# Filter part: x1 image loads and output stores cut into thirds, and the corner moves issued from the scalar engine's queue

A Trainium2 kernel in raw Bass, reviewed for correctness before it was run.

## The reference

~~~python
import numpy as np
import jax
import jax.numpy as jnp
def _softmax(x, axis=-1):
    return jax.nn.softmax(x, axis=axis)
def _gelu(x):
    return jax.nn.gelu(x, approximate=True)
def _silu(x):
    return jax.nn.silu(x)
def _sigmoid(x):
    return jax.nn.sigmoid(x)
def _layernorm(x, axis=-1, eps=1e-05):
    m = jnp.mean(x, axis=axis, keepdims=True)
    v = jnp.var(x, axis=axis, keepdims=True)
    return (x - m) / jnp.sqrt(v + eps)
def _scatter_add(tgt, idx, src, axis=0):
    return tgt.at[idx].add(src)
def _segment_sum(src, seg, n):
    return jax.ops.segment_sum(src, seg, n)
kernel_name = 'mk_conv_preact_d2_conv_nchw64_r2_ae7098'
def setup_inputs(seed: int=0):
    np.random.seed(seed)
    _w = jnp.asarray
    def _rec_inputs():
        import jax
        import jax.numpy as jnp
        _gk = jax.random.key(seed)
        x = -0.0001329 + 0.9999 * jax.random.normal(jax.random.fold_in(_gk, 1), (32, 32, 96, 96), jnp.float32)
        return x
    x = _rec_inputs()
    def _L0_conv_setup():
        import jax, jax.numpy as jnp
        import numpy as np
        from jax import lax
        E, K = (6, 3)
        def _dwconv(x, w, b):
            y = lax.conv_general_dilated(x, w, window_strides=(1, 1), padding=[(1, 1), (1, 1)], dimension_numbers=('NCHW', 'OIHW', 'NCHW'), feature_group_count=w.shape[0])
            return y + b[None, :, None, None]
        def _gate(x, fc0_w, fc0_b, fc1_w, fc1_b):
            pooled = jnp.max(x, axis=(2, 3)) + jnp.mean(x, axis=(2, 3))
            g = jax.nn.leaky_relu(pooled @ fc1_w.T + fc1_b, 0.2)
            noise = jax.nn.softplus(pooled @ fc0_w.T + fc0_b)
            nz = (noise - noise.mean(axis=1, keepdims=True)) / jnp.std(noise, axis=1, ddof=1, keepdims=True)
            _, idx = lax.top_k(g + nz, K)
            b_rows = jnp.arange(g.shape[0])[:, None]
            mask = jnp.zeros_like(g).at[b_rows, idx].set(1.0)
            logits = jnp.where(mask > 0, g, -jnp.inf)
            return jax.nn.softmax(logits, axis=1)
        key = jax.random.key(seed)
        ks = jax.random.split(key, 9)
        B, C, H, W = (32, 32, 96, 96)
        return {'x': jax.random.normal(ks[0], (B, C, H, W), jnp.float32), 'fc0_w': jax.random.normal(ks[1], (E, C), jnp.float32) * 0.1, 'fc0_b': jax.random.normal(ks[2], (E,), jnp.float32) * 0.1, 'fc1_w': jax.random.normal(ks[3], (E, C), jnp.float32) * 0.1, 'fc1_b': jax.random.normal(ks[4], (E,), jnp.float32) * 0.1, 'w1': jax.random.normal(ks[5], (E, C, 1, 3, 3), jnp.float32) * 0.1, 'b1': jax.random.normal(ks[6], (E, C), jnp.float32) * 0.1, 'w2': jax.random.normal(ks[7], (E, C, 1, 3, 3), jnp.float32) * 0.1, 'b2': jax.random.normal(ks[8], (E, C), jnp.float32) * 0.1}
    _L0_conv_all = _L0_conv_setup()
    _L0_conv_in = {k: v for k, v in _L0_conv_all.items() if k in ('fc0_w', 'fc0_b', 'fc1_w', 'fc1_b', 'w1', 'b1', 'w2', 'b2')}
    del _L0_conv_all
    def _L1_conv_setup():
        import jax, jax.numpy as jnp
        import numpy as np
        P = 8
        def _forward(x, w_in, dw_k, fft_filter, w_out):
            b, c, H, W = x.shape
            x = jnp.einsum('oc,bchw->bohw', w_in, x)
            C2 = x.shape[1]
            xp = x.reshape(b, C2, H // P, P, W // P, P).transpose(0, 1, 2, 4, 3, 5)
            xf = jnp.fft.rfft2(xp.astype(jnp.float32)) * fft_filter
            xp = jnp.fft.irfft2(xf, s=(P, P))
            x = xp.transpose(0, 1, 2, 4, 3, 5).reshape(b, C2, H, W)
            y = jax.lax.conv_general_dilated(x, dw_k, window_strides=(1, 1), padding='SAME', dimension_numbers=('NCHW', 'OIHW', 'NCHW'), feature_group_count=C2)
            hid = C2 // 2
            x1, x2 = (y[:, :hid], y[:, hid:])
            g = jax.nn.gelu(x1, approximate=False) * x2
            return jnp.einsum('oc,bchw->bohw', w_out, g)
        key = jax.random.key(seed)
        k1, k2, k3, k4 = jax.random.split(key, 4)
        dim, hidden = (32, 85)
        h2 = hidden * 2
        x = jax.random.normal(k1, (4, dim, 128, 128), dtype=jnp.float32)
        w_in = jax.random.normal(k2, (h2, dim), dtype=jnp.float32) * 0.02
        dw_k = jax.random.normal(k3, (h2, 1, 3, 3), dtype=jnp.float32) * 0.02
        fft_filter = jnp.ones((h2, 1, 1, P, P // 2 + 1), dtype=jnp.float32)
        w_out = jax.random.normal(k4, (dim, hidden), dtype=jnp.float32) * 0.02
        return {'x': x, 'w_in': w_in, 'dw_k': dw_k, 'fft_filter': fft_filter, 'w_out': w_out}
    _L1_conv_all = _L1_conv_setup()
    _L1_conv_in = {k: v for k, v in _L1_conv_all.items() if k in ('w_in', 'dw_k', 'fft_filter', 'w_out')}
    del _L1_conv_all
    return {'x': x, 'L0_conv_fc0_w': _L0_conv_in['fc0_w'], 'L0_conv_fc0_b': _L0_conv_in['fc0_b'], 'L0_conv_fc1_w': _L0_conv_in['fc1_w'], 'L0_conv_fc1_b': _L0_conv_in['fc1_b'], 'L0_conv_w1': _L0_conv_in['w1'], 'L0_conv_b1': _L0_conv_in['b1'], 'L0_conv_w2': _L0_conv_in['w2'], 'L0_conv_b2': _L0_conv_in['b2'], 'L1_conv_w_in': _L1_conv_in['w_in'], 'L1_conv_dw_k': _L1_conv_in['dw_k'], 'L1_conv_fft_filter': _L1_conv_in['fft_filter'], 'L1_conv_w_out': _L1_conv_in['w_out']}
def reference(x, L0_conv_fc0_w, L0_conv_fc0_b, L0_conv_fc1_w, L0_conv_fc1_b, L0_conv_w1, L0_conv_b1, L0_conv_w2, L0_conv_b2, L1_conv_w_in, L1_conv_dw_k, L1_conv_fft_filter, L1_conv_w_out):
    import jax
    import jax.numpy as jnp
    def _L0_conv_ref(x, fc0_w, fc0_b, fc1_w, fc1_b, w1, b1, w2, b2):
        import jax, jax.numpy as jnp
        import numpy as np
        from jax import lax
        E, K = (6, 3)
        def _dwconv(x, w, b):
            y = lax.conv_general_dilated(x, w, window_strides=(1, 1), padding=[(1, 1), (1, 1)], dimension_numbers=('NCHW', 'OIHW', 'NCHW'), feature_group_count=w.shape[0])
            return y + b[None, :, None, None]
        def _gate(x, fc0_w, fc0_b, fc1_w, fc1_b):
            pooled = jnp.max(x, axis=(2, 3)) + jnp.mean(x, axis=(2, 3))
            g = jax.nn.leaky_relu(pooled @ fc1_w.T + fc1_b, 0.2)
            noise = jax.nn.softplus(pooled @ fc0_w.T + fc0_b)
            nz = (noise - noise.mean(axis=1, keepdims=True)) / jnp.std(noise, axis=1, ddof=1, keepdims=True)
            _, idx = lax.top_k(g + nz, K)
            b_rows = jnp.arange(g.shape[0])[:, None]
            mask = jnp.zeros_like(g).at[b_rows, idx].set(1.0)
            logits = jnp.where(mask > 0, g, -jnp.inf)
            return jax.nn.softmax(logits, axis=1)
        cof = _gate(x, fc0_w, fc0_b, fc1_w, fc1_b)
        out = jnp.zeros_like(x)
        for e in range(E):
            h = _dwconv(x, w1[e], b1[e])
            h = jax.nn.relu(h)
            h = _dwconv(h, w2[e], b2[e])
            out = out + cof[:, e][:, None, None, None] * h
        return out
    def _L1_conv_ref(x, w_in, dw_k, fft_filter, w_out):
        import jax, jax.numpy as jnp
        import numpy as np
        P = 8
        def _forward(x, w_in, dw_k, fft_filter, w_out):
            b, c, H, W = x.shape
            x = jnp.einsum('oc,bchw->bohw', w_in, x)
            C2 = x.shape[1]
            xp = x.reshape(b, C2, H // P, P, W // P, P).transpose(0, 1, 2, 4, 3, 5)
            xf = jnp.fft.rfft2(xp.astype(jnp.float32)) * fft_filter
            xp = jnp.fft.irfft2(xf, s=(P, P))
            x = xp.transpose(0, 1, 2, 4, 3, 5).reshape(b, C2, H, W)
            y = jax.lax.conv_general_dilated(x, dw_k, window_strides=(1, 1), padding='SAME', dimension_numbers=('NCHW', 'OIHW', 'NCHW'), feature_group_count=C2)
            hid = C2 // 2
            x1, x2 = (y[:, :hid], y[:, hid:])
            g = jax.nn.gelu(x1, approximate=False) * x2
            return jnp.einsum('oc,bchw->bohw', w_out, g)
        return _forward(x, w_in, dw_k, fft_filter, w_out)
    def _gn(v, G=32, eps=1e-05):
        B_, C_, H_, W_ = v.shape
        g = v.reshape(B_, G, C_ // G, H_, W_)
        m = jnp.mean(g, axis=(2, 3, 4), keepdims=True)
        s = jnp.var(g, axis=(2, 3, 4), keepdims=True)
        return ((g - m) / jnp.sqrt(s + eps)).reshape(v.shape)
    def _ln_c(v, eps=1e-06):
        m = jnp.mean(v, axis=1, keepdims=True)
        s = jnp.var(v, axis=1, keepdims=True)
        return (v - m) / jnp.sqrt(s + eps)
    def _ln_t(v, eps=1e-05):
        m = jnp.mean(v, axis=-1, keepdims=True)
        s = jnp.var(v, axis=-1, keepdims=True)
        return (v - m) / jnp.sqrt(s + eps)
    def _to_tokens(v):
        B_, C_, H_, W_ = v.shape
        return v.reshape(B_, C_, H_ * W_).transpose(0, 2, 1)
    def _from_tokens(t, like):
        B_, C_, H_, W_ = like.shape
        return t.transpose(0, 2, 1).reshape(B_, C_, H_, W_)
    x = x + _L0_conv_ref(_gn(x), L0_conv_fc0_w, L0_conv_fc0_b, L0_conv_fc1_w, L0_conv_fc1_b, L0_conv_w1, L0_conv_b1, L0_conv_w2, L0_conv_b2)
    x = x + _L1_conv_ref(_gn(x), L1_conv_w_in, L1_conv_dw_k, L1_conv_fft_filter, L1_conv_w_out)
    return x
_drawn_inputs = setup_inputs
def setup_inputs(seed=0):
    import zlib
    import numpy as np
    out = dict(_drawn_inputs(seed))
    spreads = {'L1_conv_fft_filter': (1.0, 0.6)}
    factors = {'L0_conv_fc0_w': 4.745,
     'L0_conv_fc1_b': 8.0,
     'L0_conv_b1': 4.307,
     'L1_conv_w_in': 8.0,
     'L1_conv_dw_k': 8.0,
     'L1_conv_w_out': 8.0}
    for name, (base, spread) in spreads.items():
        noise = np.random.default_rng([zlib.crc32(name.encode()), seed]).standard_normal(out[name].shape)
        drawn = base * np.exp(spread * noise) if base else spread * noise
        out[name] = jnp.asarray(drawn.astype(out[name].dtype))
    for name, factor in factors.items():
        out[name] = (out[name] * factor).astype(out[name].dtype)
    return out
~~~

## The kernel before

This version passed the check below.

Parts that the change does not touch are left out, as marked.

~~~python
from contextlib import ExitStack
import numpy as np
import concourse.bass as bass
from concourse import mybir
F32 = mybir.dt.float32
I32 = mybir.dt.int32
ALU = mybir.AluOpType
ACT = mybir.ActivationFunctionType
AX = mybir.AxisListType
P = 128
B, C, H, W = 32, 32, 96, 96
E, K = 6, 3
IMG = P // C
G = B // IMG
PX = H * W
WP = W + 2
TAPS = [(dy, dx) for dy in range(3) for dx in range(3)]
NT = len(TAPS)
GN_EPS = 1e-5
NBLK = 3
RO = H // NBLK
RH = RO + 2
RI = RO + 4
Q = 4
J = C // Q
GB = 2
NGRP = B // GB
NSET = B * J
GJ = GB * J
KX = 3 * RI
# ... lines 31 to 33 left out
XF = C * NBLK * WP
NXIN = 2
JH = J // 2
# ... lines 37 to 58 left out
def constant_rows():
# ... lines 60 to 73 left out
    return np.tile(v.reshape(12, 1, NBLK * WP), (1, C, 1)).reshape(12, XF).astype(np.float32)
# ... lines 75 to 80 left out
GATE = ["msum", "mean", "d", "dsum", "dd", "dv", "vsum", "veps", "mx",
# ... lines 82 to 87 left out
NG = len(GATE)
NORM = ["msum", "mean", "d", "dd", "dv", "vsum", "veps", "rstd", "nmr"]
NN = len(NORM)
def experts_part(nc, x, fc0_w, fc0_b, fc1_w, fc1_b, w1, b1, w2, b2, x1, norm2):
# ... lines 92 to 98 left out
    tri_c = inl(np.tile(np.tril(np.ones((E, E)), -1).reshape(1, E, E), (GB, 1, 1)), "lower_first")
    slot_c = inl(np.tile(np.arange(E).reshape(1, E), (GB, 1)), "numbers")
    tab2 = nc.dram_tensor("conv2_tables", [E * RH, T2W], F32, kind="Internal")
    xv = x.rearrange("b (f j) (k r) w -> b f r (j k) w", f=Q, k=NBLK)
    x1v = x1.ap().rearrange("g (b f j) (k r w) -> (g b) f r (j k) w", b=IMG, f=Q, k=NBLK, r=RO)
    n2v = norm2.ap().rearrange("g (b f j) t -> (g b) j f t", b=IMG, f=Q)
    with ExitStack() as ctx:
        def sb(name, shape, dt=F32):
            return ctx.enter_context(nc.sbuf_tensor(name, shape, dt))
        def sem(name):
            return ctx.enter_context(nc.semaphore(name))
# ... lines 110 to 152 left out
        ps1 = ctx.enter_context(nc.psum_tensor("ps1", [P, 4, 512], F32))
        ps2 = ctx.enter_context(nc.psum_tensor("ps2", [P, 2, 512], F32))
        pgA = ctx.enter_context(nc.psum_tensor("pgA", [P, 512], F32))
        pgB = ctx.enter_context(nc.psum_tensor("pgB", [P, 512], F32))
# ... lines 157 to 159 left out
        NUN = NU1 + NU2
# ... lines 161 to 167 left out
        s_tw = sem("tables2_stored")
        s_xr = [sem(f"x_image_loaded{i}") for i in range(4)]
        s_st = [sem(f"x1_stored{i}") for i in range(4)]
        s_xi = [sem(f"x_rows_ready{i}") for i in range(NXIN)]
# ... lines 172 to 193 left out
        PEG = ["moments", "logits", "rows", "scale", "bias"]
        pe_at = lambda g, name: g * len(PEG) + PEG.index(name) + 1
        NCONST = 4 + E
        NGC = 6 + GB * (2 * Q + 2)
# ... lines 198 to 215 left out
        def _(sp):
# ... lines 217 to 231 left out
            def load_image(n):
# ... lines 233 to 236 left out
                for f in range(Q):
                    sp.dma_start(xres[s][RO * f:RO * f + RO, :, :].rearrange("p j (k w) -> p (j k) w", k=NBLK),
                                 xv[n, f]).then_inc(s_xr[s], 16)
            def store_image(n):
                s = n % 4
                sp.wait_ge(s_ev, (n + 1) * J)
                for f in range(Q):
                    sp.dma_start(x1v[n, f], xres[s][RO * f:RO * f + RO, :, :].rearrange("p j (k w) -> p (j k) w", k=NBLK)
                                 ).then_inc(s_st[s], 16)
            def load_taps2(n):
# ... lines 247 to 307 left out
        def _(pool):
            MS = nc.gpsimd.memset
# ... lines 310 to 315 left out
            last.then_inc(s_set, 1)
            pool.wait_ge(s_tpe, NUN)
            MS(xin[1][:, :], 0.0).then_inc(s_set, 1)
            def power(g):
                pool.wait_ge(s_gd, gate_at(g, "veps"))
                nc.gpsimd.tensor_tensor(rstd, veps, mhalf[:, :], ALU.pow).then_inc(s_gq, 1)
            def istd_(g):
                pool.wait_ge(s_gd, gate_at(g, "var"))
                nc.gpsimd.tensor_tensor(istd, var, mhalf[0:GB, 0:1], ALU.pow).then_inc(s_gq, 1)
            def norm_power(g):
                pool.wait_ge(s_nd, norm_at(g, "veps"))
                nc.gpsimd.tensor_tensor(ns[:, 2, :], ns[:, 6, :], mhalf[:, :], ALU.pow).then_inc(s_nq, 1)
            def taps1(n):
                pool.wait_ge(s_gd, gate_at(n // GB, "esi"))
                if n == 0:
                    pool.wait_ge(s_ta, NU1 // 2 + 1)
                    pool.wait_ge(s_td, NU1 // 2)
                es = [pool.value_load(esi[n // GB % 2][n % GB:n % GB + 1, s:s + 1], min_val=0, max_val=E - 1)
                      for s in range(K)]
                scale = rs[n // GB % 2][0:K1, n % GB, :].rearrange("p (f j) -> p f j", f=Q)
                for h in range(2):
                    if n > 0:
                        pool.wait_ge(s_c1, ((n - 1) * J + (h + 1) * JH) * 2)
                    for s in range(K):
                        nc.gpsimd.tensor_tensor(
# ... lines 341 to 358 left out
        def _(act):
            A = nc.scalar.activation
            def gate_noise(g):
                act.wait_ge(s_gd, gate_at(g, "nabs"))
                A(ex[:, 0:E], na[:, 0:E], ACT.Exp).then_inc(s_ga, 1)
                act.wait_ge(s_ga, 3 * g + 1)
                A(ln[:, 0:E], ex[:, 0:E], ACT.Ln, bias=1.0).then_inc(s_ga, 1)
            def gate_softmax(g):
                act.wait_ge(s_gd, gate_at(g, "nmax"))
                A(cexp, gsel, ACT.Exp, bias=nmax).then_inc(s_ga, 1)
            def relu(T, h):
                p, n = 2 * T + h, T // J
                if T % J == 0 and h == 0:
                    act.wait_ge(s_gd, gate_at(n // GB, "sc"))
                if h == 0 and T >= 3:
                    act.wait_ge(s_c2, T - 2)
                act.wait_ge(s_c1, p + 1)
                A(hid[T % 3][0:M1, 2 * h:2 * h + 2, :, 1:1 + W],
                  ps1[0:M1, 2 * h:2 * h + 2, 0:NBLK * W].rearrange("p c (k w) -> p c k w", k=NBLK),
                  ACT.Relu, scale=sc[n // GB % 2][0:M1, n % GB:n % GB + 1]).then_inc(s_rl, 1)
            gdma = lambda o, i: act.dma_start(o, i).then_inc(s_gc, 16)
            with nc.allow_non_contiguous_dma(reason="small gate tables, once"):
                gdma(ident[:, :], eye_c.ap())
# ... lines 382 to 393 left out
            for v in range(0, NUN, 2):
                act.wait_ge(s_tpe, v + 1)
                copy_table(nc.scalar.copy, v).then_inc(s_ta, 1)
            gate_noise(0)
            gate_softmax(0)
            act.wait_ge(s_set, NSET0)
            relu(0, 0)
            relu(0, 1)
            for T in range(NSET):
                g, u = T // GJ, T % GJ
                if T + 1 < NSET:
                    relu(T + 1, 0)
                    relu(T + 1, 1)
                if g + 1 < NGRP and u == 7:
                    gate_noise(g + 1)
                if g + 1 < NGRP and u == 9:
                    gate_softmax(g + 1)
        @block.tensor
        def _(pe):
            MM = nc.tensor.matmul
# ... lines 414 to 507 left out
            for T in range(NSET):
# ... lines 509 to 511 left out
                if g + 1 < NGRP:
# ... lines 513 to 519 left out
                    if u == 11:
                        biases(g + 1)
                if g > 0 and u == 3:
                    norm_moments(g - 1)
                conv2(T)
            norm_moments(NGRP - 1)
        @block.vector
        def _(dve):
            TS, TT, STT = nc.vector.tensor_scalar, nc.vector.tensor_tensor, nc.vector.scalar_tensor_tensor
            RED, TC = nc.vector.tensor_reduce, nc.vector.tensor_copy
            by_row = lambda t: t.rearrange("p (f r) -> p f r", f=Q)
            spread_q = lambda t: t.unsqueeze(2).broadcast_to([GJ, Q, RO])
            def x_stats(n, a, e):
                dve.wait_ge(s_xr[n % 4], (n // 4 + 1) * 16 * Q)
                if n >= GB and a == 0 and n % GB == 0:
                    dve.wait_ge(s_gp, pe_at(n // GB - 1, "moments"))
                o = n % GB * J
# ... lines 537 to 654 left out
            def x1_aggr(T):
                g = T // GJ
                dve.wait_ge(s_b1, T + 1)
                if g >= 2 and T % GJ == 0:
                    dve.wait_ge(s_np, g - 1)
                nc.vector.bn_aggr(sm1[g % 2][:, T % GJ, :], bn1[:, T % 2, :]).then_inc(s_a1, 1)
# ... lines 661 to 677 left out
            for T in range(NSET):
# ... lines 679 to 705 left out
                if T >= 2:
                    x1_aggr(T - 2)
                if g > 0 and u == 3:
                    norm_moments(g - 1)
                if g > 0 and u == 4:
                    norm_rows(g - 1)
            x1_bn(NSET - 1)
# ... lines 713 to 716 left out
HID = 85
H2 = 2 * HID
T8 = 8
SR = T8
NS = H // SR
NPAIR = W // (2 * T8)
SPX = SR * W
NF = T8 // 2 + 1
NPR = W // T8
NPC = (H // T8) * NPR
NQUAD = 4
NPQ = NPC // NQUAD
PXQ = PX // NQUAD
NV = T8 * T8
NT4 = 44
NCH = 2 * NT4
NCOL = 2 * NCH
NTAPC = NV + 4 * T8 + 4
NPAIRC = NTAPC // 2
SETS = [3, 3, 3, 3, 3, 3, 2, 2]
NSETS = len(SETS)
CUT = [sum(SETS[:s]) for s in range(NSETS + 1)]
SLOTS = max(SETS)
PADR = NPR + 1
PATCHPAD = PADR * PADR
RUN = 4 * SLOTS * PATCHPAD
EDGE = PADR + 1
WSTEP = 4
NW = NPQ // WSTEP
SIDE_SHIFT = [-PADR, PADR, -1, 1]
CORNER_SHIFT = [-PADR - 1, PADR - 1, -PADR + 1, PADR + 1]
# ... lines 748 to 756 left out
def tap_columns():
    cas = cas_table()
    a = np.zeros((NT, NTAPC, T8 * T8))
    def put(q, tap, r, c):
        if 0 <= r < T8 and 0 <= c < T8:
            a[tap, q] = cas[:, :, r * T8 + c].reshape(-1) / (T8 * T8)
    for k, (dy, dx) in enumerate(TAPS):
# ... lines 764 to 766 left out
        for m in range(T8):
            q = NV + m
            if dy == 0:
                put(q, k, T8 - 1, m + dx - 1)
# ... lines 771 to 774 left out
            if dx == 2:
                put(q + 3 * T8, k, m + dy - 1, 0)
        q = NV + 4 * T8
        if (dy, dx) == (0, 0):
            put(q, k, T8 - 1, T8 - 1)
# ... lines 780 to 786 left out
def cas_twice():
    c = cas_table().reshape(T8 * T8, T8 * T8).T
    return np.tile(c, (2, 2)).astype(np.float32)
def filter_spread():
# ... lines 791 to 801 left out
    return np.tile(s.reshape(T8 * NF, T8 * T8), (1, 2)).astype(np.float32)
def border_select():
# ... lines 804 to 811 left out
    return np.tile(s.reshape(NV, NV), (2, 1)).astype(np.float32)
def filter_part(nc, x1, norm2, w_in, dw_k, filt, w_out, out):
# ... lines 814 to 818 left out
    eye_c = inl(np.tile(np.eye(NV), (2, 1)), "eye2")
    x1v = x1.ap().rearrange("g (b c) (q t) -> (g b) q c t", b=IMG, q=NQUAD)
    n2v = norm2.ap().rearrange("g (b c) t -> c (g b) t", b=IMG)
    ov = out.rearrange("n c (q h) w -> n q c (h w)", q=NQUAD)
    with ExitStack() as ctx:
        def sb(name, shape):
            return ctx.enter_context(nc.sbuf_tensor(name, shape, F32))
        def sem(name):
            return ctx.enter_context(nc.semaphore(name))
        tbl = sb("channel_tables", [P, NCH, 2 * NV])
        U = sb("hidden_patches", [P, NCH, NPC])
        gt = sb("gated", [P, NT4, NPC])
        be = [sb(f"border{i}", [P, RUN + 2 * EDGE]) for i in range(2)]
        bd = [sb(f"neighbours{i}", [P, RUN]) for i in range(2)]
        ct = [sb(f"channels_first{i}", [P, 2 * 512]) for i in range(2)]
        gl = [sb(f"gelu{i}", [P, SLOTS * NPC]) for i in range(2)]
        xr = [sb(f"x1_image{i}", [P, PXQ]) for i in range(2)]
        xn = sb("x1_normed", [P, PXQ])
        ident = sb("ident2", [P, NV])
        sel = sb("select", [P, NV])
        wi = sb("w_in_t", [P, NCOL])
        wo = sb("w_out_t", [P, 2, C])
        nrm = sb("norm_scale_bias", [P, B, 2])
        ps = ctx.enter_context(nc.psum_tensor("ps", [P, 8, 512], F32))
        NA = NPAIRC - 1
        ta = [gt[0:NT].rearrange("p a b -> p (a b)")[:, 0:NA * P], gl[0][0:NT, 0:P]]
        mid = U.rearrange("p a b -> p (a b)")[:, 0:NPAIRC * NCOL].rearrange("p (j c) -> p j c", c=NCOL)
        cas_s, fh, w_nat = xn[:, 0:P], xn[:, P:P + NCOL], xn[:, 512:512 + H2]
        k_nat, kT = xn[0:NT, 768:768 + H2], xn[0:NT, 1024:1024 + NCOL]
        fT, spr = xn[0:T8 * NF, 1280:1280 + H2], xn[0:T8 * NF, 1536:1536 + P]
        s_c = sem("tables_loaded")
        s_nw = sem("norm_loaded")
        s_ow = sem("w_out_loaded")
        s_z = sem("zeroed")
        s_k = sem("weights_sorted")
        s_f = sem("filter_spread")
        s_fe = sem("filter_copied")
        s_a = sem("taps_done")
        s_ae = sem("taps_filtered")
        s_x = sem("pixels_done")
        s_xe = [sem(f"pixels_copied{i}") for i in range(2)]
        s_xr = [sem(f"x1_loaded{i}") for i in range(2)]
        s_os = [sem(f"out_stored{i}") for i in range(2)]
        s_xn = sem("x1_normed")
        s_w = sem("w_in_done")
        s_we = [sem(f"w_in_copied{i}") for i in range(2)]
        s_p = sem("border_done")
        s_pe = [sem(f"border_copied{i}") for i in range(2)]
        s_b = [sem(f"neighbours_moved{i}") for i in range(2)]
        s_bc = [sem(f"corners_moved{i}") for i in range(2)]
        s_h = sem("hidden_own_done")
        s_y = sem("hidden_done")
        s_g = sem("gelu_done")
        s_m = sem("gated_done")
        s_t = sem("transposed")
        s_te = [sem(f"transposed_copied{i}") for i in range(2)]
        s_wo = sem("w_out_done")
        s_r = sem("residual_added")
        block = ctx.enter_context(nc.Block())
        NMOVE = 4
        NG = NPAIRC // 2
        GX = ([(slice(2 * j, 2 * (j + min(5, 32 - j)) - 1, 2), j, min(5, 32 - j)) for j in range(0, 32, 5)]
              + [(slice(NV + a, NV + a + 49, 16), 32 + 4 * a, 4) for a in range(4)] + [(slice(NV + 4, NV + 21, 16), 48, 2)])
        NGX = len(GX)
        def need(eng, s, value):
            if value > 0:
                eng.wait_ge(s, value)
        def half(h):
            return slice(NV * h, NV * h + NV)
        def table_columns(e, h):
            cols, _j, _n = GX[e]
            step = h if cols.step == 2 else 8 * h
            return tbl[:, :, cols.start + step:cols.stop + step:cols.step].rearrange("p c q -> p q c")
        def sorted_channels(copy, to, frm):
            for h in range(2):
                for odd in range(2):
                    first, n = channels_at(h, odd)
                    o = to[:, NCH * h:NCH * h + NCH].rearrange("p (y t) -> p y t", y=2)[:, :, odd:odd + 2 * n - 1:2]
                    last = copy(o, frm.rearrange("p (y t) -> p y t", y=2)[:, :, first:first + 2 * n - 1:2])
            return last
        def patches_of(v):
            return v // 3, 4 * (v % 3)
        @block.sync
        def _(sp):
            cdma = lambda o, i: sp.dma_start(o, i).then_inc(s_c, 16)
            def load(n):
                b = n % 2
                need(sp, s_os[b], n // 2 * 16 * NQUAD)
                for q in range(NQUAD):
                    sp.dma_start(xr[b][C * q:C * q + C, :], x1v[n, q]).then_inc(s_xr[b], 16)
            def store(n):
                b = n % 2
                sp.wait_ge(s_r, (n + 1) * NW)
                for q in range(NQUAD):
                    sp.dma_start(ov[n, q], xr[b][C * q:C * q + C, :]).then_inc(s_os[b], 16)
            def move(S):
                b = S % 2
                sp.wait_ge(s_pe[0], S + 1)
                sp.wait_ge(s_pe[1], S + 1)
                need(sp, s_y, 2 * (S - 1))
                for a in range(4):
                    f = EDGE + SIDE_SHIFT[a]
                    sp.dma_start(bd[b][a:P:8, :], be[b][a:P:8, f:f + RUN]).then_inc(s_b[b], 16)
            with nc.allow_non_contiguous_dma(reason="small weight tables, once"):
                cdma(fT, filt.rearrange("o a b u v -> (a b u v) o"))
                cdma(spr, spread_c.ap())
                cdma(k_nat, dw_k.rearrange("o a u v -> (a u v) o"))
                cdma(ta[0], taps_c.ap()[:, 0:NA * P])
                cdma(ta[1], taps_c.ap()[:, NA * P:NPAIRC * P])
                cdma(cas_s, cas_c.ap())
                for q in range(NQUAD):
                    cdma(w_nat[C * q:C * q + C, :], w_in.rearrange("o c -> c o"))
                load(0)
                for q in range(NQUAD):
                    sp.dma_start(nrm[C * q:C * q + C, :, :], n2v).then_inc(s_nw, 16)
                sp.wait_ge(s_z, 1)
                for odd in range(2):
                    for x in range(2):
                        out_half = x ^ odd
                        g = NT4 * out_half
                        n = min(NT4, HID - g)
                        sp.dma_start(wo[NV * x:NV * x + n, odd, :], w_out.rearrange("c o -> o c")[g:g + n, :]).then_inc(s_ow, 16)
            sp.dma_start(sel[:, :], select_c.ap()).then_inc(s_ow, 16)
            sp.dma_start(ident[:, :], eye_c.ap()).then_inc(s_ow, 16)
            load(1)
            for k in range(B):
                for s in range(NSETS):
                    move(NSETS * k + s)
                    if s == 1 and k > 0:
                        store(k - 1)
                    if s == 4 and k > 0 and k + 1 < B:
                        load(k + 1)
            store(B - 1)
            for b in range(2):
                sp.wait_ge(s_os[b], B // 2 * 16 * NQUAD)
        @block.gpsimd
        def _(pool):
            MS = nc.gpsimd.memset
            MS(kT, 0.0)
            MS(wi[:, :], 0.0)
            MS(ct[0][:, :], 0.0)
            MS(ct[1][:, :], 0.0)
            MS(wo[:, :, :], 0.0).then_inc(s_z, 1)
            pool.wait_ge(s_z, 1)
            pool.wait_ge(s_c, 16 * 10)
            sorted_channels(nc.gpsimd.tensor_copy, kT, k_nat)
            sorted_channels(nc.gpsimd.tensor_copy, wi, w_nat).then_inc(s_k, 1)
            for i in range(2):
                MS(be[i][:, :], 0.0)
                MS(bd[i][:, :], 0.0)
            MS(tbl[:, :, NV:2 * NV], 0.0).then_inc(s_z, 1)
            pool.wait_ge(s_nw, 16 * NQUAD)
            pool.wait_ge(s_x, 2 * NGX)
            def move_corners(S):
                b = S % 2
                pool.wait_ge(s_pe[0], S + 1)
                pool.wait_ge(s_pe[1], S + 1)
                need(pool, s_y, 2 * (S - 1))
                for j in range(4):
                    f, r = EDGE + CORNER_SHIFT[j], 8 * j + 4
                    pool.dma_start(bd[b][r:P:NV, :], be[b][r:P:NV, f:f + RUN]).then_inc(s_bc[b], 16)
            for k in range(B):
                pool.wait_ge(s_xr[k % 2], (k // 2 + 1) * 16 * NQUAD)
                need(pool, s_w, 2 * NW * k)
                o = xn.rearrange("p (k c r w) -> p k c r w", k=3, r=T8, c=NPR)
                i = xr[k % 2].rearrange("p (k r c w) -> p k c r w", k=3, r=T8, c=NPR)
                for r in range(3):
                    last = nc.gpsimd.tensor_scalar(o[:, r], i[:, r], nrm[:, k, 0:1], nrm[:, k, 1:2], ALU.mult, ALU.add)
                last.then_inc(s_xn, 1)
                for s in range(NSETS):
                    move_corners(NSETS * k + s)
        def w_in_copy(eng, copy, pair, k, v):
            eng.wait_ge(s_w, 2 * (NW * k + v) + pair + 1)
            o = U.rearrange("p c (q n) -> p q n c", q=NQUAD)[:, 2 * pair:2 * pair + 2, WSTEP * v:WSTEP * v + WSTEP, :]
            i = ps[:, 4 + 2 * pair:6 + 2 * pair, 0:WSTEP * NCH].rearrange("p q (n c) -> p q n c", c=NCH)
            copy(o, i).then_inc(s_we[pair], 1)
        def border_copy(eng, copy, part, S):
            b, n = S % 2, SETS[S % NSETS]
            eng.wait_ge(s_p, S + 1)
            need(eng, s_b[b], S // 2 * NMOVE * 16)
            need(eng, s_bc[b], S // 2 * NMOVE * 16)
            for i in (2 * part, 2 * part + 1):
                o = be[b][:, EDGE:EDGE + RUN].rearrange("p (i u r c) -> p i u r c", i=4, u=SLOTS, r=PADR)
                last = copy(o[:, i, 0:n, 0:NPR, 0:NPR], ps[:, 4 + i, 0:n * NPC].rearrange("p (u r c) -> p u r c", u=n, r=NPR))
            last.then_inc(s_pe[part], 1)
        def transposed_copy(eng, copy, x, k, v):
            j, r = NW * k + v, slice(NV * x, NV * x + NT4)
            eng.wait_ge(s_t, j + 1)
            need(eng, s_wo, j - 1)
            copy(ct[j % 2][r, :], ps[r, 0:2, :].rearrange("p a b -> p (a b)")).then_inc(s_te[x], 1)
        @block.scalar
        def _(act):
            A = nc.scalar.activation
            act.wait_ge(s_z, 2)
            for e in range(NGX):
                act.wait_ge(s_x, 2 * e + 1)
                n = GX[e][2]
                nc.scalar.copy(table_columns(e, 0), ps[:, 2 * (e % 2), 0:n * NCH].rearrange("p (q c) -> p q c", c=NCH)).then_inc(s_xe[0], 1)
            def gelu(S, odd):
                n = SETS[S % NSETS] * NPC
                act.wait_ge(s_y, 2 * S + odd + 1)
                need(act, s_m, 2 * S + odd - 1)
                A(gl[odd][:, 0:n], ps[:, 2 * odd, 0:n], ACT.Gelu).then_inc(s_g, 1)
            for k in range(B + 1):
                for v in range(NW):
                    if k < B:
                        w_in_copy(act, nc.scalar.copy, 0, k, v)
                    if k > 0:
                        transposed_copy(act, nc.scalar.copy, 0, k - 1, v)
                if k < B:
                    border_copy(act, nc.scalar.copy, 0, NSETS * k)
                    border_copy(act, nc.scalar.copy, 0, NSETS * k + 1)
                    for s in range(NSETS):
                        if s + 2 < NSETS:
                            border_copy(act, nc.scalar.copy, 0, NSETS * k + s + 2)
                        gelu(NSETS * k + s, 0)
                        gelu(NSETS * k + s, 1)
        @block.tensor
        def _(pe):
            MM = nc.tensor.matmul
            pe.wait_ge(s_c, 16 * 10)
            MM(ps[:, 0, 0:H2], spr, fT, start=True, stop=True).then_inc(s_f, 1)
            pe.wait_ge(s_k, 1)
            for g in range(NG):
                need(pe, s_ae, g - 3)
                for j in range(2 * g, 2 * g + 2):
                    h, r = divmod(j, NA)
                    o = (j - 2 * g) * NCOL
                    last = MM(ps[:, 4 + g % 4, o:o + NCOL], ta[h][:, r * P:(r + 1) * P], kT, start=True, stop=True)
                last.then_inc(s_a, 1)
            pe.wait_ge(s_ae, NG)
            for e in range(NGX):
                _cols, j, n = GX[e]
                for h in range(2):
                    need(pe, s_xe[h], e - 1)
                    for g in range(2):
                        last = MM(ps[half(g), 2 * (e % 2) + h, 0:n * NCH], cas_s[half(h), half(g)],
                                  mid[half(h), j:j + n, NCH * g:NCH * g + NCH], start=True, stop=True)
                    last.then_inc(s_x, 1)
            def w_in_step(k, v, pair):
                if v == 0 and pair == 0:
                    pe.wait_ge(s_xn, k + 1)
                need(pe, s_we[pair], NW * k + v)
                if k == 0 and v == 0:
                    pe.wait_ge(s_xe[pair], NGX)
                for i in range(WSTEP):
                    for q in (2 * pair, 2 * pair + 1):
                        cq = slice(C * q, C * q + C)
                        for h in range(2):
                            last = MM(ps[half(h), 4 + q, i * NCH:(i + 1) * NCH], xn[cq, (WSTEP * v + i) * NV:(WSTEP * v + i + 1) * NV], wi[cq, NCH * h:NCH * h + NCH],
                                      start=True, stop=True)
                last.then_inc(s_w, 1)
            def border(S):
                k, s = divmod(S, NSETS)
                need(pe, s_pe[0], S)
                need(pe, s_pe[1], S)
                if s == 0:
                    pe.wait_ge(s_we[0], NW * (k + 1))
                    pe.wait_ge(s_we[1], NW * (k + 1))
                for odd in range(2):
                    for m in range(CUT[s], CUT[s + 1]):
                        o = (m - CUT[s]) * NPC
                        for y in range(2):
                            i, j = 2 * odd + y, NT4 * y + 2 * m + odd
                            for h in range(2):
                                last = MM(ps[half(h ^ y), 4 + i, o:o + NPC], tbl[half(h), j, NV:2 * NV], U[half(h), j, :],
                                          start=True, stop=True)
                last.then_inc(s_p, 1)
            def hidden(S):
                k, s = divmod(S, NSETS)
                need(pe, s_m, 2 * S)
                if s == 0:
                    need(pe, s_r, NW * k)
                for m in range(CUT[s], CUT[s + 1]):
                    o = (m - CUT[s]) * NPC
                    for y in range(2):
                        for odd in range(2):
                            i, j = 2 * odd + y, NT4 * y + 2 * m + odd
                            for h in range(2):
                                first = m == CUT[s]
                                last = MM(ps[half(h ^ odd), i, o:o + NPC], tbl[half(h), j, 0:NV], U[half(h), j, :],
                                          start=first, stop=True, skip_group_check=not first)
                last.then_inc(s_h, 1)
            def add_neighbours(S):
                b, n = S % 2, SETS[S % NSETS]
                pe.wait_ge(s_h, S + 1)
                pe.wait_ge(s_b[b], (S // 2 + 1) * NMOVE * 16)
                pe.wait_ge(s_bc[b], (S // 2 + 1) * NMOVE * 16)
                v = bd[b].rearrange("p (i u r c) -> p i u r c", i=4, u=SLOTS, r=PADR)
                for odd in range(2):
                    for y in range(2):
                        i = 2 * odd + y
                        for h in range(2):
                            last = MM(ps[half(h ^ odd), i, 0:n * NPC], sel[half(h ^ y), :], v[half(h ^ y), i, 0:n, 0:NPR, 0:NPR],
                                      start=False, stop=True, skip_group_check=True)
                    last.then_inc(s_y, 1)
            def transposes(k, v):
                j = NW * k + v
                if v == 0:
                    pe.wait_ge(s_m, 2 * NSETS * (k + 1))
                need(pe, s_te[0], j)
                need(pe, s_te[1], j)
                for q in range(NQUAD):
                    for i in range(2):
                        for odd in range(2):
                            n = NPQ * q + WSTEP * v + 2 * i + odd
                            o = P * q + NV * i
                            for x in range(2):
                                r = half(x ^ odd)
                                last = MM(ps[NV * x:NV * x + NT4, odd, o:o + NV], gt[r, :, n], ident[r, :], start=True, stop=True)
                last.then_inc(s_t, 1)
            def w_out_step(k, v):
                j = NW * k + v
                pe.wait_ge(s_te[0], j + 1)
                pe.wait_ge(s_te[1], j + 1)
                need(pe, s_r, j - 1)
                for odd in range(2):
                    for q in range(NQUAD):
                        o = ps[C * q:C * q + C, 2 + j % 2, 0:WSTEP * NV].rearrange("p (i s n) -> p s i n", i=2, s=2)[:, odd]
                        last = MM(o, wo[:, odd, :], ct[j % 2][:, 512 * odd + P * q:512 * odd + P * q + P], start=True, stop=True)
                last.then_inc(s_wo, 1)
            pe.wait_ge(s_ow, 16 * 6)
            for k in range(B + 1):
                for v in range(NW):
                    if k < B:
                        w_in_step(k, v, 0)
# ... lines 1145 to 1147 left out
                        if v > 0:
                            w_out_step(k - 1, v - 1)
                if k > 0:
                    w_out_step(k - 1, NW - 1)
                if k < B:
                    border(NSETS * k)
                    border(NSETS * k + 1)
                    for s in range(NSETS):
                        if s + 2 < NSETS:
                            border(NSETS * k + s + 2)
                        hidden(NSETS * k + s)
                        add_neighbours(NSETS * k + s)
        @block.vector
        def _(dve):
            TT, TC = nc.vector.tensor_tensor, nc.vector.tensor_copy
            nc.vector.memset(fh, 0.0).then_inc(s_fe, 1)
            dve.wait_ge(s_fe, 1)
            dve.wait_ge(s_f, 1)
            sorted_channels(TC, fh, ps[:, 0, 0:H2]).then_inc(s_fe, 1)
            dve.wait_ge(s_fe, 2)
            for g in range(NG):
                dve.wait_ge(s_a, g + 1)
                TT(mid[:, 2 * g:2 * g + 2, :], ps[:, 4 + g % 4, 0:2 * NCOL].rearrange("p (j c) -> p j c", c=NCOL),
                   fh.unsqueeze(1).broadcast_to([P, 2, NCOL]), ALU.mult).then_inc(s_ae, 1)
            dve.wait_ge(s_z, 2)
            for e in range(NGX):
                dve.wait_ge(s_x, 2 * e + 2)
                n = GX[e][2]
                TC(table_columns(e, 1), ps[:, 2 * (e % 2) + 1, 0:n * NCH].rearrange("p (q c) -> p q c", c=NCH)).then_inc(s_xe[1], 1)
            def gate(S, odd):
                k, s = divmod(S, NSETS)
                n = SETS[s]
                dve.wait_ge(s_g, 2 * S + odd + 1)
                if s == 0:
                    need(dve, s_t, NW * k)
                o = gt.rearrange("p (t s) n -> p t s n", s=2)[:, CUT[s]:CUT[s + 1], odd, :]
                TT(o, gl[odd][:, 0:n * NPC].rearrange("p (t m) -> p t m", m=NPC),
                   ps[:, 2 * odd + 1, 0:n * NPC].rearrange("p (t m) -> p t m", m=NPC), ALU.mult).then_inc(s_m, 1)
            def residual(k, v):
                j = NW * k + v
                if v == 0:
                    dve.wait_ge(s_xr[k % 2], (k // 2 + 1) * 16 * NQUAD)
                dve.wait_ge(s_wo, j + 1)
                r, c = patches_of(v)
                t = xr[k % 2].rearrange("p (k r c w) -> p k r c w", k=3, r=T8, c=NPR)[:, r, :, c:c + WSTEP, :]
                TT(t, ps[:, 2 + j % 2, 0:WSTEP * NV].rearrange("p (c r w) -> p r c w", c=WSTEP, r=T8), t, ALU.add).then_inc(s_r, 1)
            for k in range(B + 1):
                for v in range(NW):
                    if k < B:
                        w_in_copy(dve, TC, 1, k, v)
                    if k > 0:
                        transposed_copy(dve, TC, 1, k - 1, v)
                        if v > 0:
                            residual(k - 1, v - 1)
                if k > 0:
                    residual(k - 1, NW - 1)
                if k < B:
                    border_copy(dve, TC, 1, NSETS * k)
                    border_copy(dve, TC, 1, NSETS * k + 1)
                    for s in range(NSETS):
                        if s + 2 < NSETS:
                            border_copy(dve, TC, 1, NSETS * k + s + 2)
                        gate(NSETS * k + s, 0)
                        gate(NSETS * k + s, 1)
_INS = ["x", "L0_conv_fc0_w", "L0_conv_fc0_b", "L0_conv_fc1_w", "L0_conv_fc1_b", "L0_conv_w1", "L0_conv_b1",
        "L0_conv_w2", "L0_conv_b2", "L1_conv_w_in", "L1_conv_dw_k", "L1_conv_fft_filter", "L1_conv_w_out"]
def build(nc, x, fc0_w, fc0_b, fc1_w, fc1_b, w1, b1, w2, b2, w_in, dw_k, filt, w_out, out):
    x1 = nc.dram_tensor("x1", [G, P, PX], F32, kind="Internal")
    norm2 = nc.dram_tensor("norm2", [G, P, 2], F32, kind="Internal")
    experts_part(nc, x, fc0_w, fc0_b, fc1_w, fc1_b, w1, b1, w2, b2, x1, norm2)
    filter_part(nc, x1, norm2, w_in, dw_k, filt, w_out, out)
def kernel(**inputs):
    import numpy as _np
    import concourse.bacc as _bacc
    from concourse import mybir as _mybir
    from concourse.bass_utils import run_bass_kernel_spmd as _run
    nc = _bacc.Bacc("TRN2", target_bir_lowering=False, num_devices=1)
    arrays, args = {}, []
    for name in _INS:
        a = _np.ascontiguousarray(inputs[name])
        arrays[f"in_{name}_dram"] = a
        args.append(nc.dram_tensor(f"in_{name}_dram", a.shape, _mybir.dt.from_np(a.dtype), kind="ExternalInput").ap())
    out = nc.dram_tensor("out_0_dram", (B, C, H, W), F32, kind="ExternalOutput").ap()
# ... lines 1231 to 1234 left out
~~~

## The change

The second half of the kernel keeps two image buffers, `xr[0]` and `xr[1]`, and now moves each image in three bands of 8 rows per quarter instead of in one piece. A band is stored as soon as its three residual steps are done, and the matching band of the image two ahead is loaded once that store has freed it, so transfers start earlier and spread over the image. The corner moves go from the gpsimd queue to the scalar engine's queue. This takes their descriptor work off gpsimd, which is then free to normalise the next image early.

~~~diff
--- before.py
+++ after.py
@@ -875,8 +875,9 @@
         s_wo = sem("w_out_done")
         s_r = sem("residual_added")
         block = ctx.enter_context(nc.Block())
         NMOVE = 4
+        THIRD = PXQ // 3
         NG = NPAIRC // 2
         GX = ([(slice(2 * j, 2 * (j + min(5, 32 - j)) - 1, 2), j, min(5, 32 - j)) for j in range(0, 32, 5)]
               + [(slice(NV + a, NV + a + 49, 16), 32 + 4 * a, 4) for a in range(4)] + [(slice(NV + 4, NV + 21, 16), 48, 2)])
         NGX = len(GX)
@@ -900,18 +901,20 @@
             return v // 3, 4 * (v % 3)
         @block.sync
         def _(sp):
             cdma = lambda o, i: sp.dma_start(o, i).then_inc(s_c, 16)
-            def load(n):
+            def load(n, r):
                 b = n % 2
-                need(sp, s_os[b], n // 2 * 16 * NQUAD)
+                need(sp, s_os[b], (3 * (n // 2 - 1) + r + 1) * 16 * NQUAD)
                 for q in range(NQUAD):
-                    sp.dma_start(xr[b][C * q:C * q + C, :], x1v[n, q]).then_inc(s_xr[b], 16)
-            def store(n):
+                    sp.dma_start(xr[b][C * q:C * q + C, THIRD * r:THIRD * (r + 1)],
+                                 x1v[n, q, :, THIRD * r:THIRD * (r + 1)]).then_inc(s_xr[b], 16)
+            def store(n, r):
                 b = n % 2
-                sp.wait_ge(s_r, (n + 1) * NW)
+                sp.wait_ge(s_r, n * NW + 3 * r + 3)
                 for q in range(NQUAD):
-                    sp.dma_start(ov[n, q], xr[b][C * q:C * q + C, :]).then_inc(s_os[b], 16)
+                    sp.dma_start(ov[n, q, :, THIRD * r:THIRD * (r + 1)],
+                                 xr[b][C * q:C * q + C, THIRD * r:THIRD * (r + 1)]).then_inc(s_os[b], 16)
             def move(S):
                 b = S % 2
                 sp.wait_ge(s_pe[0], S + 1)
                 sp.wait_ge(s_pe[1], S + 1)
@@ -927,9 +930,10 @@
                 cdma(ta[1], taps_c.ap()[:, NA * P:NPAIRC * P])
                 cdma(cas_s, cas_c.ap())
                 for q in range(NQUAD):
                     cdma(w_nat[C * q:C * q + C, :], w_in.rearrange("o c -> c o"))
-                load(0)
+                for r in range(3):
+                    load(0, r)
                 for q in range(NQUAD):
                     sp.dma_start(nrm[C * q:C * q + C, :, :], n2v).then_inc(s_nw, 16)
                 sp.wait_ge(s_z, 1)
                 for odd in range(2):
@@ -939,19 +943,27 @@
                         n = min(NT4, HID - g)
                         sp.dma_start(wo[NV * x:NV * x + n, odd, :], w_out.rearrange("c o -> o c")[g:g + n, :]).then_inc(s_ow, 16)
             sp.dma_start(sel[:, :], select_c.ap()).then_inc(s_ow, 16)
             sp.dma_start(ident[:, :], eye_c.ap()).then_inc(s_ow, 16)
-            load(1)
+            for r in range(3):
+                load(1, r)
             for k in range(B):
+                if k > 0:
+                    store(k - 1, 0)
+                    store(k - 1, 1)
+                    if k + 1 < B:
+                        load(k + 1, 0)
+                        load(k + 1, 1)
                 for s in range(NSETS):
                     move(NSETS * k + s)
                     if s == 1 and k > 0:
-                        store(k - 1)
-                    if s == 4 and k > 0 and k + 1 < B:
-                        load(k + 1)
-            store(B - 1)
+                        store(k - 1, 2)
+                    if s == 3 and k > 0 and k + 1 < B:
+                        load(k + 1, 2)
+            for r in range(3):
+                store(B - 1, r)
             for b in range(2):
-                sp.wait_ge(s_os[b], B // 2 * 16 * NQUAD)
+                sp.wait_ge(s_os[b], 3 * (B // 2) * 16 * NQUAD)
         @block.gpsimd
         def _(pool):
             MS = nc.gpsimd.memset
             MS(kT, 0.0)
@@ -968,26 +980,16 @@
                 MS(bd[i][:, :], 0.0)
             MS(tbl[:, :, NV:2 * NV], 0.0).then_inc(s_z, 1)
             pool.wait_ge(s_nw, 16 * NQUAD)
             pool.wait_ge(s_x, 2 * NGX)
-            def move_corners(S):
-                b = S % 2
-                pool.wait_ge(s_pe[0], S + 1)
-                pool.wait_ge(s_pe[1], S + 1)
-                need(pool, s_y, 2 * (S - 1))
-                for j in range(4):
-                    f, r = EDGE + CORNER_SHIFT[j], 8 * j + 4
-                    pool.dma_start(bd[b][r:P:NV, :], be[b][r:P:NV, f:f + RUN]).then_inc(s_bc[b], 16)
             for k in range(B):
-                pool.wait_ge(s_xr[k % 2], (k // 2 + 1) * 16 * NQUAD)
+                pool.wait_ge(s_xr[k % 2], 3 * (k // 2 + 1) * 16 * NQUAD)
                 need(pool, s_w, 2 * NW * k)
                 o = xn.rearrange("p (k c r w) -> p k c r w", k=3, r=T8, c=NPR)
                 i = xr[k % 2].rearrange("p (k r c w) -> p k c r w", k=3, r=T8, c=NPR)
                 for r in range(3):
                     last = nc.gpsimd.tensor_scalar(o[:, r], i[:, r], nrm[:, k, 0:1], nrm[:, k, 1:2], ALU.mult, ALU.add)
                 last.then_inc(s_xn, 1)
-                for s in range(NSETS):
-                    move_corners(NSETS * k + s)
         def w_in_copy(eng, copy, pair, k, v):
             eng.wait_ge(s_w, 2 * (NW * k + v) + pair + 1)
             o = U.rearrange("p c (q n) -> p q n c", q=NQUAD)[:, 2 * pair:2 * pair + 2, WSTEP * v:WSTEP * v + WSTEP, :]
             i = ps[:, 4 + 2 * pair:6 + 2 * pair, 0:WSTEP * NCH].rearrange("p q (n c) -> p q n c", c=NCH)
@@ -1018,8 +1020,16 @@
                 n = SETS[S % NSETS] * NPC
                 act.wait_ge(s_y, 2 * S + odd + 1)
                 need(act, s_m, 2 * S + odd - 1)
                 A(gl[odd][:, 0:n], ps[:, 2 * odd, 0:n], ACT.Gelu).then_inc(s_g, 1)
+            def move_corners(S):
+                b = S % 2
+                act.wait_ge(s_pe[0], S + 1)
+                act.wait_ge(s_pe[1], S + 1)
+                need(act, s_y, 2 * (S - 1))
+                for j in range(4):
+                    f, r = EDGE + CORNER_SHIFT[j], 8 * j + 4
+                    act.dma_start(bd[b][r:P:NV, :], be[b][r:P:NV, f:f + RUN]).then_inc(s_bc[b], 16)
             for k in range(B + 1):
                 for v in range(NW):
                     if k < B:
                         w_in_copy(act, nc.scalar.copy, 0, k, v)
@@ -1027,13 +1037,17 @@
                         transposed_copy(act, nc.scalar.copy, 0, k - 1, v)
                 if k < B:
                     border_copy(act, nc.scalar.copy, 0, NSETS * k)
                     border_copy(act, nc.scalar.copy, 0, NSETS * k + 1)
+                    move_corners(NSETS * k)
+                    move_corners(NSETS * k + 1)
                     for s in range(NSETS):
                         if s + 2 < NSETS:
                             border_copy(act, nc.scalar.copy, 0, NSETS * k + s + 2)
                         gelu(NSETS * k + s, 0)
                         gelu(NSETS * k + s, 1)
+                        if s + 2 < NSETS:
+                            move_corners(NSETS * k + s + 2)
         @block.tensor
         def _(pe):
             MM = nc.tensor.matmul
             pe.wait_ge(s_c, 16 * 10)
@@ -1185,9 +1199,9 @@
                    ps[:, 2 * odd + 1, 0:n * NPC].rearrange("p (t m) -> p t m", m=NPC), ALU.mult).then_inc(s_m, 1)
             def residual(k, v):
                 j = NW * k + v
                 if v == 0:
-                    dve.wait_ge(s_xr[k % 2], (k // 2 + 1) * 16 * NQUAD)
+                    dve.wait_ge(s_xr[k % 2], 3 * (k // 2 + 1) * 16 * NQUAD)
                 dve.wait_ge(s_wo, j + 1)
                 r, c = patches_of(v)
                 t = xr[k % 2].rearrange("p (k r c w) -> p k r c w", k=3, r=T8, c=NPR)[:, r, :, c:c + WSTEP, :]
                 TT(t, ps[:, 2 + j % 2, 0:WSTEP * NV].rearrange("p (c r w) -> p r c w", c=WSTEP, r=T8), t, ALU.add).then_inc(s_r, 1)
~~~

## The check

The check is the build for the chip, then a run in the instruction-level simulator with its race detector on. The run must end, and the outputs must be finite and agree with the reference within bounds. The ways it can end:

A. it passes
B. a data race: two accesses to the same memory (SBUF, PSUM or DRAM) that nothing orders, a PSUM bank conflict among them
C. a semaphore race: a wait that different increments can meet, or an increment or clear that is not ordered with a wait and can change what the wait sees
D. deadlock or hang: instructions wait on each other for ever, whether the build finds the cycle, the simulator stops, or the run times out
E. NaN or inf turns up in an output or on the way
F. wrong values: finite, but they differ from the reference by more than the check allows
G. a read of memory that was never written or still holds another tile's data, or an access out of bounds
H. the build refuses the kernel: no space, an operand or instruction that the hardware rules do not allow, or a check of the builder such as low-precision accumulation
I. the chip stops the program with an error

## The review, before the run

**Geometry.** `PXQ` is 2304 and `THIRD` is 768, which is 8 rows of 96. The residual's view `"p (k r c w)"` with k=3 selects the same 768-element bands. `NW` is 9 and `patches_of(v)` gives band `v // 3`. So `sp.wait_ge(s_r, n * NW + 3 * r + 3)` is exactly the end of band r. Slicing the last axis of `ov` and `x1v` is legal and in bounds.

**`s_xr`.** Each image adds 3·4·16 = 192. Pool and DVE wait for `3 * (k // 2 + 1) * 16 * NQUAD`, the full total. The next load into that buffer follows a store that follows a residual, so no later increment can meet these waits early. Safe.

**Corner moves on ACT.**
- `move_corners(S)` waits for both `s_pe` at S+1 and for `s_y` at 2(S-1), as before.
- `border_copy(S+2)` needs the corners of S. Sets 8k and 8k+1 are issued before the loop and S+2 after `gelu(S, 1)`, so each is queued in time.
- DVE does `border_copy(S+2)` before `gate(S, 0)`, and PE does `border(S+2)` before `hidden(S)`, so ACT's wait on `s_pe[1]` closes no cycle.
- `s_bc[b]` for S+2 rises only after `add_neighbours(S)` has passed its wait on S. Safe.
- Corner partitions are 4 mod 8 and side partitions 0–3 mod 8, so they do not overlap.
- ACT has waited for `s_z` at 2, so the memsets of `bd` and `be` come first.

**SP order and deadlock.** `store(k-1, 0)` and `store(k-1, 1)` now precede the moves of image k. They need `residual(k-1, 5)`, which depends on image k-1's gates, all moved in the previous trip, and on `w_in_step(k)`, whose loads were issued in trip k-1 or in the preamble. `store(k-1, 2)` at s==1 comes before `load(k+1, 2)` at s==3. No cycle. The final wait, 3·16·64 = 3072, matches the 48 band stores per buffer.

**`s_os`, the least trusted place.** The order in trip k is `store(k - 1, 0)`, `store(k - 1, 1)`, `load(k + 1, 0)`, `load(k + 1, 1)`. Both stores increment the same `s_os[b]`, 64 each. The second store waits only on `s_r`; nothing waits for the first store to complete.

Take k=1, so n=2 and b=0. `load(2, 0)` evaluates `need(sp, s_os[b], (3 * (n // 2 - 1) + r + 1) * 16 * NQUAD)` to 64. Eight store DMAs worth 128 may be in flight. The 64 can be the four DMAs of band 0, or part of band 0 and part of band 1.

The Trainium skill's DMA page states that completion is not FIFO per issuing engine. It also states that two DMAs in flight on one semaphore can satisfy a threshold before the earlier one has landed. So the wait does not prove that band 0 has been read out. The same happens for every k from 1 to B-2.

The other thresholds are sound. `load(k+1, 1)` waits for 128 of the 128 issued, and `load(k+1, 2)` waits for 192 of 192. The old code also waited for everything issued (`n // 2 * 16 * NQUAD`), so this ambiguity is new. In simulated time band 0 probably finishes first, three residual steps ahead, so values would likely be right. A detector that works from ordering still has a wait with several possible suppliers. It could instead report the read of `xr` against the load as a plain data race, or accept it if it treats one queue's DMAs as completing in order.

**Numerics and initialisation.** Arithmetic is unchanged, there are no new dtypes, and no PSUM accesses change.

A 13%, B 9%, C 73%, D 2%, E 0.5%, F 1%, G 0.5%, H 0.8%, I 0.2%.

Forecast: C.

## The result

The version failed with a semaphore race.

~~~text
SemaphoreRace: SP (I-18248) waits for semaphore $154 out_stored0 >= 64, which can be met by SP (I-18238) (incremented it to 16), SP (I-18239) (incremented it to 32), SP (I-18240) (incremented it to 48), SP (I-18241) (incremented it to 64) and also by SP (I-18243) (incremented it to 80), SP (I-18244) (incremented it to 96), SP (I-18245) (incremented it to 112), SP (I-18246) (incremented it to 128): on hardware the wait may pass after either.
~~~

## The repair

A later version passed the same check. Against the failing version:

~~~diff
--- before.py
+++ after.py
@@ -852,19 +852,19 @@
         s_z = sem("zeroed")
         s_k = sem("weights_sorted")
         s_f = sem("filter_spread")
         s_fe = sem("filter_copied")
         s_a = sem("taps_done")
         s_ae = sem("taps_filtered")
         s_x = sem("pixels_done")
         s_xe = [sem(f"pixels_copied{i}") for i in range(2)]
         s_xr = [sem(f"x1_loaded{i}") for i in range(2)]
-        s_os = [sem(f"out_stored{i}") for i in range(2)]
+        s_os = [[sem(f"out_stored{i}{r}") for r in range(3)] for i in range(2)]
         s_xn = sem("x1_normed")
         s_w = sem("w_in_done")
         s_we = [sem(f"w_in_copied{i}") for i in range(2)]
         s_p = sem("border_done")
         s_pe = [sem(f"border_copied{i}") for i in range(2)]
         s_b = [sem(f"neighbours_moved{i}") for i in range(2)]
         s_bc = [sem(f"corners_moved{i}") for i in range(2)]
         s_h = sem("hidden_own_done")
         s_y = sem("hidden_done")
@@ -898,28 +898,28 @@
                     last = copy(o, frm.rearrange("p (y t) -> p y t", y=2)[:, :, first:first + 2 * n - 1:2])
             return last
         def patches_of(v):
             return v // 3, 4 * (v % 3)
         @block.sync
         def _(sp):
             cdma = lambda o, i: sp.dma_start(o, i).then_inc(s_c, 16)
             def load(n, r):
                 b = n % 2
-                need(sp, s_os[b], (3 * (n // 2 - 1) + r + 1) * 16 * NQUAD)
+                need(sp, s_os[b][r], n // 2 * 16 * NQUAD)
                 for q in range(NQUAD):
                     sp.dma_start(xr[b][C * q:C * q + C, THIRD * r:THIRD * (r + 1)],
                                  x1v[n, q, :, THIRD * r:THIRD * (r + 1)]).then_inc(s_xr[b], 16)
             def store(n, r):
                 b = n % 2
                 sp.wait_ge(s_r, n * NW + 3 * r + 3)
                 for q in range(NQUAD):
                     sp.dma_start(ov[n, q, :, THIRD * r:THIRD * (r + 1)],
-                                 xr[b][C * q:C * q + C, THIRD * r:THIRD * (r + 1)]).then_inc(s_os[b], 16)
+                                 xr[b][C * q:C * q + C, THIRD * r:THIRD * (r + 1)]).then_inc(s_os[b][r], 16)
             def move(S):
                 b = S % 2
                 sp.wait_ge(s_pe[0], S + 1)
                 sp.wait_ge(s_pe[1], S + 1)
                 need(sp, s_y, 2 * (S - 1))
                 for a in range(4):
                     f = EDGE + SIDE_SHIFT[a]
                     sp.dma_start(bd[b][a:P:8, :], be[b][a:P:8, f:f + RUN]).then_inc(s_b[b], 16)
             with nc.allow_non_contiguous_dma(reason="small weight tables, once"):
@@ -956,19 +956,20 @@
                 for s in range(NSETS):
                     move(NSETS * k + s)
                     if s == 1 and k > 0:
                         store(k - 1, 2)
                     if s == 3 and k > 0 and k + 1 < B:
                         load(k + 1, 2)
             for r in range(3):
                 store(B - 1, r)
             for b in range(2):
-                sp.wait_ge(s_os[b], 3 * (B // 2) * 16 * NQUAD)
+                for r in range(3):
+                    sp.wait_ge(s_os[b][r], B // 2 * 16 * NQUAD)
         @block.gpsimd
         def _(pool):
             MS = nc.gpsimd.memset
             MS(kT, 0.0)
             MS(wi[:, :], 0.0)
             MS(ct[0][:, :], 0.0)
             MS(ct[1][:, :], 0.0)
             MS(wo[:, :, :], 0.0).then_inc(s_z, 1)
             pool.wait_ge(s_z, 1)
~~~

## Why

**The fault.** In trip k of the sync engine's loop the order is:

`store(k - 1, 0)`
`store(k - 1, 1)`
`load(k + 1, 0)`
`load(k + 1, 1)`

Images k-1 and k+1 share one buffer, and both stores end in `.then_inc(s_os[b], 16)`. A band is four DMAs, so it adds 64. The only wait between the two stores is on `s_r`, which says the residual has been written. It does not say that the first store has finished. All eight DMAs can therefore be in flight when the first load reaches its wait.

**The arithmetic of the message.** `load(n, r)` waits for `(3 * (n // 2 - 1) + r + 1) * 16 * NQUAD`. For n=2, r=0 this is 64 on `out_stored0`. The message counts the first four increments to 16, 32, 48, 64 and the next four to 80, 96, 112, 128. These are the first eight increments this semaphore receives, so they belong to `store(0, 0)` and `store(0, 1)`, issued at k=1.

The formula assumes that the first 64 counts come from band 0. A counter does not record who raised it: some of band 1's counts can stand in for some of band 0's. The detector says the wait "may pass after either". The load behind it writes `xr[0]` columns 0 to 767, which `store(0, 0)` reads.

The pattern repeats for every k from 1 to 30. At k=3, `load(4, 0)` waits for 256, while 192 stand from image 0 and two bands of image 2 can take the count to 320. The message names only the first case.

**The waits that were sound.** `load(2, 1)` needs 128 when 128 have been issued, and `load(2, 2)` needs 192 of 192. The earlier kernel also waited for everything issued: its `n // 2 * 16 * NQUAD` came after one whole-image store. The ambiguity arose from putting a second store ahead of a wait meant for the first.

**The repair.** Three changes belong together:
- `s_os` becomes one semaphore per buffer and band, and the store increments `s_os[b][r]`.
- The load waits with `need(sp, s_os[b][r], n // 2 * 16 * NQUAD)`. For `load(2, 0)` this is 64 on a semaphore that only `store(0, 0)` has raised.
- The closing wait runs over the three bands, each at 16·64 = 1024.

The next increment of `s_os[0][0]` is `store(2, 0)`. It needs a residual of image 2, which waits for all of image 2's loads in `s_xr`, so it follows `load(2, 0)`. Each threshold again equals all that has been issued to its semaphore. This is a cure and not a silencing: passing the wait now means that all four DMAs of that band have completed. The store order and the early loading are kept.

**What had no part in it.** The corner moves on the scalar queue, the tripled thresholds on `s_xr`, the slicing by `THIRD` and the places of `store(k - 1, 2)` and `load(k + 1, 2)` are the same in the version that passed.

**What is not settled.** Keeping one semaphore per buffer and making `load(k + 1, 0)` wait for both bands would also remove the ambiguity, at the price of a later load (not run). No run shows output values from the failing version.

## On a chip

The Trainium skill's DMA page says that a DMA's engines finish independently and that two DMAs in flight on one semaphore can meet a threshold before the earlier one is done, so the wait for 64 could pass before `store(0, 0)` is done. No hardware run is shown. Whether and how often it would happen is open, since band 1 is stored only after three further residual steps.

## The review in hindsight

The review was right in letter and cause. What decided it was writing out the issue order of one trip and comparing the threshold with the count in flight: `load(2, 0)` evaluates to 64 while "Eight store DMAs worth 128 may be in flight". The message shows exactly those numbers.

It also checked the neighbouring thresholds, 128 of 128 and 192 of 192. That isolated the first load of each trip as the only doubtful one, and the repair leaves the rest of the design alone. It kept some chance for a plain data race or a pass, depending on how the detector treats DMAs of one queue; the result settles that the detector does not take them as completing in order. No real flaw in the reasoning is visible.

## What to carry to other kernels

When one transfer is cut into pieces that share a semaphore, compare each wait's threshold with the total that can have been issued by then. If the threshold is lower and no other wait makes the earlier piece complete before the later one is issued, the wait cannot tell which piece finished, even when all pieces come from one queue. Give each piece in flight its own semaphore, or wait for everything issued, and check that the next increment of that semaphore can only follow the wait.
